# A change to a kernel

A Trainium2 kernel in raw Bass. Each change is traced through the code before it is run; then its result is given, and at the end why.

## The inputs

The reference program's inputs, by name, type and shape:

~~~text
L0_attn_x: float32 [1, 4096, 256]
L0_attn_W_in: float32 [4384, 256]
L0_attn_b_in: float32 [4384]
L0_attn_conv_w: float32 [2304, 4]
L0_attn_dt_bias: float32 [32]
L0_attn_A_log: float32 [32]
L0_attn_D: float32 [32]
L0_attn_norm_w: float32 [2048]
L0_attn_W_out: float32 [256, 2048]
L0_attn_b_out: float32 [256]
L0_ffn_w_gate: float32 [16, 256]
L0_ffn_w1_e: float32 [16, 128, 256]
L0_ffn_w3_e: float32 [16, 128, 256]
L0_ffn_w2_e: float32 [16, 256, 128]
L0_ffn_w1_s: float32 [256, 256]
L0_ffn_w3_s: float32 [256, 256]
L0_ffn_w2_s: float32 [256, 256]
L1_attn_Wq: float32 [256, 256]
L1_attn_gq: float32 [256]
L1_attn_bq: float32 [256]
L1_attn_Wk: float32 [256, 256]
L1_attn_gk: float32 [256]
L1_attn_bk: float32 [256]
L1_attn_Wv: float32 [256, 256]
L1_attn_gv: float32 [256]
L1_attn_bv: float32 [256]
L1_attn_Wp: float32 [256, 256]
L1_attn_bp: float32 [256]
L1_ffn_Wg: float32 [8, 256]
L1_ffn_W1: float32 [8, 512, 256]
L1_ffn_W2: float32 [8, 512, 256]
L1_ffn_W3: float32 [8, 256, 512]
~~~

## The kernel

This version passes the check below. Parts that the changes do not touch are left out, as marked.

~~~python
import numpy as np
import concourse.bass as bass
from concourse import mybir
from contextlib import ExitStack
F32 = mybir.dt.float32
I32 = mybir.dt.int32
ALU = mybir.AluOpType
ACT = mybir.ActivationFunctionType
AX = mybir.AxisListType
ds = bass.ds
P = 128
S, D = 4096, 256
# ... lines 13 to 15 left out
BIG = 4
GT = BIG * P
NG = T // BIG
# ... lines 19 to 24 left out
BLK = TB * P
NB = S // BLK
NQ = 4
HQ = H // NQ
CQ = CH // NQ
# ... lines 30 to 47 left out
SHARED_EARLY = 6
# ... lines 49 to 51 left out
class Step:
    def __init__(self, n):
        self.n = n
    def back(self, lag):
        return Step(self.n - lag)
    def inside(self, total):
        return 0 <= self.n < total
    def slot(self, ring):
        return self.n % ring
# ... lines 61 to 65 left out
def reached(eng, sem, step, ring=0, per=1):
    at = step.back(ring)
    if at.n >= 0:
        eng.wait_ge(sem, at.n * per + per)
def landed(eng, sems, step, ring=0):
    at = step.back(ring)
    if at.n >= 0:
        eng.wait_ge(sems[at.slot(len(sems))], at.rounds(len(sems)) * 16 + 16)
# ... lines 74 to 84 left out
def tokens(dram, t, n=1):
    return dram.rearrange("(t p) d -> p t d", p=P)[:, ds(t, n), :]
# ... lines 87 to 112 left out
        "before": sb("before", [P, P]),
# ... lines 114 to 130 left out
class Shared:
    def __init__(self, nc, ctx, sem, xnT, w13s, w2s, sh_dram):
        sb = lambda n, s, d=F32: ctx.enter_context(nc.sbuf_tensor("f_" + n, s, d))
        ps = lambda n: ctx.enter_context(nc.psum_tensor("f_" + n, [P, GT], F32))
# ... lines 135 to 137 left out
        self.h1, self.h3, self.d_ps = ps("h1"), ps("h3"), [ps("d0"), ps("d1")]
# ... lines 139 to 141 left out
    def up(self, pe, j):
        g, c = divmod(j, 2)
# ... lines 144 to 150 left out
    def down(self, pe, g):
        pe.wait_ge(self.s_hs, 2 * g + 2)
        for u in range(BIG):
            if u % 2 == 0 and g:
                pe.wait_ge(self.s_dk, 2 * g - 1 + u // 2)
            for c in range(FS // P):
                ins = self.nc.tensor.matmul(self.d_ps[u // 2][:, u % 2 * D:(u % 2 + 1) * D], self.hs[:, g % 2, c, u * P:(u + 1) * P],
# ... lines 158 to 167 left out
    def keep_down(self, act, g):
        if g >= 2:
            act.wait_ge(self.s_st[g % 2], g // 2 * 16)
        for half in range(2):
            act.wait_ge(self.s_dn, 2 * g + half + 1)
            self.nc.scalar.activation(self.out[:, g % 2, 2 * half:2 * half + 2, :].rearrange("p t d -> p (t d)"),
                                      self.d_ps[half][:], ACT.Copy).then_inc(self.s_dk, 1)
    def multiply(self, pool, j):
        g, c = divmod(j, 2)
# ... lines 177 to 181 left out
    def store(self, sp, g):
        sp.wait_ge(self.s_dk, 2 * g + 2)
        sp.dma_start(tokens(self.sh_dram, g * BIG, BIG), self.out[:, g % 2]).then_inc(self.s_st[g % 2], 16)
    def stored(self, sp):
        for n in range(2):
            sp.wait_ge(self.s_st[n], SHARED_EARLY // 2 * 16)
def norm_phase(nc, sem, tag, k, xs, x_dram, xnT, rows, w_small, small, ns, loads, blank, xn, s_row, bias_dt, u, z, s_weights):
    ctx = ExitStack()
    sb = lambda n, s, d=F32: ctx.enter_context(nc.sbuf_tensor(tag + n, s, d))
    ps = lambda n: ctx.enter_context(nc.psum_tensor(tag + n, [P, GT], F32))
    with ctx:
# ... lines 193 to 204 left out
        with nc.Block() as block:
            @block.sync
            def _(sp):
                for n in range(4):
                    sp.dma_start(xs[:, n * 8:n * 8 + 8, :], tokens(x_dram, n * 8, 8)).then_inc(s_x[n], 16)
                for load in loads:
                    load(sp)
                def step(s):
                    g = s.back(1)
                    if g.inside(NG):
                        reached(sp, s_xn, g)
                        sp.dma_start(tokens(rows, g.n * BIG, BIG), xn[:, g.slot(4)]).then_inc(s_row[g.slot(4)], 16)
                pipeline(NG, 1, step)
            @block.vector
            def _(dve):
                link = Chain(dve, s_small)
                def moments(part):
                    dve.wait_ge(s_x[part], 16)
                    for t in range(part * T // PARTS, (part + 1) * T // PARTS):
                        nc.vector.bn_stats(stats[:, t, :], xs[:, t, :]).then_inc(s_stats, 1)
# ... lines 225 to 240 left out
                def step(s):
                    if s.inside(NG):
# ... lines 243 to 247 left out
                        landed(dve, s_row, s, 4)
                        for u in range(BIG):
                            t = s.n * BIG + u
                            ins = nc.vector.tensor_scalar(xn[:, s.slot(4), u, :], xs[:, t, :], mean[:, t:t + 1],
                                                          rstd[:, t:t + 1], ALU.subtract, ALU.mult)
                        ins.then_inc(s_xn, 1)
                    q = s.back(LATE)
                    if q.inside(NG):
# ... lines 256 to 272 left out
            def _(act):
# ... lines 274 to 277 left out
                def step(s):
                    if s.n in (3, 5):
                        root((s.n + 1) // 2)
                    g = s.back(1)
                    if g.inside(NG):
# ... lines 283 to 286 left out
                    p = s.back(2)
                    if p.inside(NG):
                        reached(act, s_q, p, 2)
                        reached(act, s_p, p)
                        nc.scalar.activation(proj[:, p.slot(2), :], p_ps[:], ACT.Copy).then_inc(s_pc, 1)
# ... lines 292 to 296 left out
            def _(pe):
                def step(s):
                    if s.inside(NG):
                        reached(pe, s_tc, s, 1)
                        reached(pe, s_xn, s)
                        for u in range(BIG):
                            for c in range(KD):
                                ins = nc.tensor.transpose(t_ps[c][:, u * P:(u + 1) * P],
                                                          xn[:, s.slot(4), u, c * P:(c + 1) * P], k["ident"][:])
                        ins.then_inc(s_t, 1)
                    p = s.back(2)
                    if p.inside(NG):
# ... lines 309 to 314 left out
                    q = s.back(3)
                    if q.inside(NG):
                        reached(pe, s_qc, q, 1)
                        reached(pe, s_pc, q)
                        for u in range(BIG):
                            ins = nc.tensor.transpose(q_ps[:, u * P:(u + 1) * P],
                                                      proj[:, q.slot(2), u * P:(u + 1) * P], k["ident"][:])
                        ins.then_inc(s_q, 1)
                pipeline(NG, 3, step)
def ranks(nc, link, dst, src, n, buf):
    v = nc.vector
    for e in range(n):
        one = src[:, :, e:e + 1]
        if e + 1 < n:
            ins = v.tensor_tensor(buf[:, :, e + 1:, e], one.to_broadcast([P, T, n - 1 - e]), src[:, :, e + 1:], ALU.is_ge)
        if e:
            ins = v.tensor_tensor(buf[:, :, :e, e], one.to_broadcast([P, T, e]), src[:, :, :e], ALU.is_gt)
    link(ins)
    link(v.tensor_reduce(dst, buf[:], AX.X, ALU.add))
def route_phase(nc, sem, k, small, posi, pay, etab_i, decay, s_blank, s_row, shared):
    ctx = ExitStack()
    e_n, k_n, nt = E0, K0, NT0
# ... lines 337 to 339 left out
    ps = lambda n: ctx.enter_context(nc.psum_tensor("r0_" + n, [P, GT], F32))
    with ctx, Semaphores(nc, sem) as own:
# ... lines 342 to 362 left out
        with nc.Block() as block:
# ... lines 364 to 371 left out
                    nc.tensor.matmul(within[:, 0:W], k["before"][:], flat, start=True, stop=True)
# ... lines 373 to 388 left out
            def _(dve):
# ... lines 390 to 414 left out
                for j, dst in enumerate((r4, w4)):
                    link(v.tensor_tensor(dst, rank8[:, :, j * M:(j + 1) * M].unsqueeze(2).to_broadcast([P, T, GR0, M]),
# ... lines 417 to 453 left out
def decay_work(nc, ctx, sem, k, small, u, z, a_log, dt, tabs, acum_dram, eacum_dram, w_out, norm_col, s_sh, big,
               within, totals, side):
    sb = lambda n, s, d=F32: ctx.enter_context(nc.sbuf_tensor(n, s, d))
    ps = lambda n: ctx.enter_context(nc.psum_tensor(n, [P, GT], F32))
# ... lines 458 to 472 left out
    UPS = 2 * SHARED_EARLY
# ... lines 474 to 547 left out
    def sync(sp):
        for (d, s), sm in zip(big, s_big):
            sp.dma_start(d[:], s).then_inc(sm, 16)
        sp.wait_ge(s_far, 1)
        for b in range(1, VB):
            sp.dma_start(acum_dram.rearrange("t q b h l -> (t q) b h l")[:, b, :, 0:b * VW],
                         far[:, :, 0:b * VW].to_broadcast([P, HQ, b * VW])).then_inc(s_st, 16)
        for g in range(3):
            side.store(sp, g)
        for sm in s_big:
            sp.wait_ge(sm, 16)
        sp.wait_ge(s_rowc, 2)
        for b in range(VB):
            for g in range(T // BIG):
                sp.dma_start(acum_dram[g * BIG:(g + 1) * BIG, :, b, :, b * VW:P].rearrange("a q h l -> (a q) h l"),
                             rowsT[:, g, b * VW:P]).then_inc(s_st, 16)
        sp.wait_ge(s_rowe, 1)
        sp.dma_start(eacum_dram.rearrange("(g a) h l -> (a h) g l", a=BIG), rowsE).then_inc(s_st, 16)
        for g in range(3, SHARED_EARLY):
            side.store(sp, g)
        sp.wait_ge(s_st, 16 * (VB - 1 + VB * T // BIG + 1))
        side.stored(sp)
# ... lines 570 to 579 left out
def slots(body):
    for n in range(NB * NQ + DEPTH):
        def at(lag):
            i, q = divmod(n - lag, NQ)
            return (i, q) if 0 <= i < NB else None
        body(at(0), at(1), at(2))
def ssd_phase(nc, sem, k, xpad, w_proj, w_out, bias, conv, d_col, dt, tabs, acum_dram, eacum_dram, ss, mo_dram,
# ... lines 587 to 591 left out
    with ctx:
# ... lines 593 to 644 left out
        with nc.Block() as block:
            @block.sync
            def _(sp):
                def token_rows(i, t):
                    if i:
                        sp.wait_ge(s_scat[t], i * (K0 * 16))
                    row = tokens(rows, i * TB + t)
                    sp.dma_start(xrow[:, t, :, 0:D], row.to_broadcast([P, K0, D])).then_inc(s_row[t], 16)
                    sp.dma_start(xrow[:, t, :, D:RW].bitcast(I32), pay[:, i * TB + t]).then_inc(s_row[t], 16)
                def row_matrix(n):
                    if n >= NB * STEPS:
                        return
                    i, s = divmod(n, STEPS)
                    q, t = divmod(s, TB)
                    diag.wait(sp, i, s - 3)
                    for b in range(VB):
                        src = acum_dram[ds(i * TB + t, 1), q, b].rearrange("a h l -> (a h l)")
                        sp.dma_start(ar[b * VW:(b + 1) * VW, s % 4].rearrange("p h l -> p (h l)"),
                                     src.partition_broadcast(VW)).then_inc(s_ar[s % 4], 16)
                def body(w, u, v):
# ... lines 665 to 680 left out
                    for t in range(TB):
                        s = q * TB + t
                        off.wait(sp, i, s - 1)
                        src = rows_e[ds(i * TB + t, 1), q * HQ * P:(q + 1) * HQ * P]
                        sp.dma_start(er[:, t].rearrange("p h l -> p (h l)"),
                                     src.rearrange("a n -> (a n)").partition_broadcast(P)).then_inc(s_er[t], 16)
# ... lines 687 to 692 left out
            def _(pool):
# ... lines 694 to 729 left out
                def body(w, u, v):
                    if w:
                        i, q = w
                        for n in range(q * TB, q * TB + TB):
                            t, r = divmod(n, K0)
# ... lines 735 to 759 left out
            def _(act):
# ... lines 761 to 783 left out
                def square(i, q, t):
                    s = q * TB + t
                    gated.wait(act, i, s + 1)
                    src = gT[:, q % 2 * CQ:(q % 2 + 1) * CQ, t * P:(t + 1) * P]
                    if q:
                        summed.wait(act, i, s - 3)
                        a(sq[:, s % 2], src, ACT.Square).then_inc(squared.sem, 1)
                    else:
                        folded.wait(act, i, 0)
                        a(sqacc[:, t], src, ACT.Square).then_inc(squared.sem, 1)
# ... lines 794 to 803 left out
                def body(w, u, v):
# ... lines 805 to 823 left out
                    if v and v[1] == NQ - 1:
# ... lines 825 to 829 left out
                        act.dma_start(tokens(mo_dram, i * TB, TB), mo[:]).then_inc(s_mo, 16)
# ... lines 831 to 838 left out
            def _(dve):
# ... lines 840 to 896 left out
                def body(w, u, v):
# ... lines 898 to 901 left out
                    if u and u[1] == 0:
# ... lines 903 to 909 left out
                        src = tr[:, 0:BLK].rearrange("p (t c) -> p t c", t=TB)
                        turned.wait(dve, i, 1)
                        v_.tensor_tensor(gm[:], src, middle(k["upto"][:], TB), ALU.mult).then_inc(turn_kept.sem, 1)
                        turned.wait(dve, i, 2)
                        upd.wait(dve, i, 0)
                        v_.tensor_copy(btok[:], src).then_inc(turn_kept.sem, 1)
# ... lines 916 to 935 left out
            def _(pe):
# ... lines 937 to 972 left out
                def update(i, q, t):
                    s = q * TB + t
                    hddd.wait(pe, i, s + 1)
                    grown.wait(pe, i, s)
                    mm(up[:], btok[:, t, :], hdd[:, s % 2], start=True, stop=True).then_inc(upd.sem, 1)
                def inside(i, q, t):
                    s = q * TB + t
                    mixed.wait(pe, i, s + 1)
                    turn_kept.wait(pe, i, 2 + (q + 1) * CQ)
                    for h in range(HQ):
                        c = h // 2
                        half = slice(h % 2 * HP, (h % 2 + 1) * HP)
                        ins = mm(yt[s % 2][half, c * P:(c + 1) * P], hdt[:, q % 2, t, h * HP:(h + 1) * HP], ar[:, s % 4, h, :],
                                 start=False, stop=True, skip_group_check=True)
                    ins.then_inc(diag.sem, 1)
                def project_out(i, q, t):
                    s = q * TB + t
                    gated.wait(pe, i, s + 1)
                    if s == 0:
                        mok.wait(pe, i, 0)
                    for c in range(CQ):
                        cc = q * CQ + c
                        ins = mm(out_ps[:, t * D:(t + 1) * D], gT[:, q % 2 * CQ + c, t * P:(t + 1) * P], w_out[:, cc, :],
                                 start=s == 0 and c == 0, stop=cc == CH - 1, skip_group_check=True)
                    ins.then_inc(outd.sem, 1)
                def add_up(i):
                    folded.wait(pe, i, 2 * TB)
                    turn_kept.wait(pe, i + 1 if i + 1 < NB else i, 2 + CQ if i + 1 < NB else CC)
                    ss_kept.wait(pe, i, 0)
                    for t in range(TB):
                        ins = mm(tr[:, BLK + t:BLK + t + 1], sqf[:, t, :], k["ones"][:, 0:1], start=True, stop=True)
                    ins.then_inc(ss_done.sem, 1)
                def body(w, u, v):
                    soon, late = fresh(w[1]) if w else ([None] * 4, [])
                    if u and u[1] == 0:
                        turn(u[0], 0)
                    for c in range(CQ):
                        if u:
                            project_gate(*u, c)
                            if u[1] == 0 and c == 0:
                                turn(u[0], 1)
                        if soon[c] is not None:
                            project(w[0], soon[c])
                        if u:
                            if u[1] == 1 and c == 0:
                                ss_kept.wait(pe, u[0], 0)
                            turn(u[0], 2 + u[1] * CQ + c)
                    if w:
                        project(w[0], late[0])
                    if u:
                        from_state(*u, 0)
                        inside(*u, 0)
                        update(*u, 0)
                    if w:
                        project(w[0], late[1])
                    if v:
                        project_out(*v, 1)
                    if u:
                        from_state(*u, 1)
                        inside(*u, 1)
                        update(*u, 1)
                    if v and v[1] == NQ - 1:
                        add_up(v[0])
                    if u:
                        project_out(*u, 0)
                slots(body)
class Experts:
    def __init__(self, up, down, nu, nd, up_at, down_at):
        self.up, self.down, self.nu, self.nd, self.up_at, self.down_at = up, down, nu, nd, up_at, down_at
    def load(self, q, e, s):
        q.dma_start(self.up_at(e), self.up[:, :, e * self.nu:(e + 1) * self.nu]).then_inc(s, 16)
        q.dma_start(self.down_at(e, 0, self.nd), self.down[:, e * self.nd:(e + 1) * self.nd]).then_inc(s, 16)
def expert_phase(nc, sem, tag, k, rows, lists, by_slot, etab, experts, e_n, f, nt, y_dram, xnT, s_first=None, beside=None, s_yg=None, ahead=None):
    ctx = ExitStack()
    sb = lambda n, s, d=F32: ctx.enter_context(nc.sbuf_tensor(tag + n, s, d))
    ps = lambda n, w=GT: ctx.enter_context(nc.psum_tensor(tag + n, [P, w], F32))
    FC = f // P
    UB = max(1, 2 * f // GT)
    with ctx:
        sorted_rows = by_slot is not None
# ... lines 1053 to 1059 stand in the diff
        load = experts.load
        xgT = sb("xgT", [P, 2, KD, P])
        sil = sb("sil", [P, 2, f])
        hid = sb("hid", [P, 3, f])
        halves = not sorted_rows
        fixed = xnT[:, :, 0:KD * 2 * f].rearrange("p r (c w) -> p r c w", c=KD)
        y = sb("y", [P, YR, D])
        gate_of = lambda n: xg[:, n % XR, D:D + 1] if sorted_rows else gate[:, n:n + 1]
        slot_id, target = (sb("slot_id", [P, nt], I32), sb("target", [P, nt], I32)) if sorted_rows else (None, None)
        row_of = lambda n: (target if sorted_rows else aimed)[:, n:n + 1]
        s_slots, s_target = sem(f"{tag}slot_id_rows"), sem(f"{tag}targets")
        x_ps = ps("x_ps")
        u_ps = [[ps(f"u{r}{b}") for b in range(UB)] for r in range(2)]
        d_ps = [ps("d0"), ps("d1")]
        s_y = [sem.lasting(f"{tag}y_scattered{n}") for n in range(YR)]
        s_xt, s_xk, s_up, s_sil, s_hid, s_dn, s_wa, s_wd = (sem(tag + n) for n in (
            "x_turned", "x_kept", "up_done", "silu_done", "hidden", "down_done", "up_fixed_by_scalar", "up_fixed_by_vector"))
        s_yk = [sem(f"{tag}y_kept{n}") for n in range(2)]
        def y_kept(eng, n):
            if n >= 0:
                eng.wait_ge(s_yk[n % 2], n // 2 + 1)
        def reader(eng):
            numbers = {}
            def number(s):
                if s.inside(nt) and s.n not in numbers:
                    numbers[s.n] = eng.value_load(etab[0:1, ds(s.n, 1)], min_val=0, max_val=e_n - 1)
                return numbers.get(s.n)
            return number
        with nc.Block() as block:
            @block.sync
            def _(sp):
                def row_tile(n):
                    sp.dma_start(xg[:, n % XR, :], by_slot[n * P:(n + 1) * P, :]).then_inc(s_xg[n % XR], 16)
                if sorted_rows:
                    row_tile(0)
                    row_tile(1)
                    load(sp, 0, s_w)
                    for n in range(2, XR):
                        row_tile(n)
                    for n in range(1, e_n):
# ... lines 1100 to 1107 stand in the diff
                        y_half(sp, y_dram, beside.yg, h, s_yg)
                    return
                for n in range(held, e_n):
                    sp.wait_ge(s_w, 32 * n)
                    load(sp, n, s_w)
                sp.wait_ge(s_w, 32 * e_n)
            @block.gpsimd
            def _(pool):
                def gather(n):
                    pool.wait_ge(s_xt, n - XR + 1)
                    pool.wait_ge(s_xg[n % XR], n // XR * 16)
                    pool.indirect_dma_start(xg[:, n % XR, :], None, rows,
                                            bass.IndirectOffsetOnAxis(source[:, n:n + 1], 0)).then_inc(s_xg[n % XR], 16)
                def aim(n):
                    pool.wait_ge(s_xg[n % XR], n // XR * 16 + 16)
                    nc.gpsimd.tensor_tensor(target[:, n:n + 1], xg[:, n % XR, D + 1:RW].bitcast(I32), slot_id[:, n:n + 1],
                                            ALU.add).then_inc(s_target, 1)
                def add_rows(n):
                    y_kept(pool, n)
                    if n == 0:
                        pool.wait_ge(s_first, NG * 16)
                    else:
                        pool.wait_ge(s_y[(n - 1) % YR], (n - 1) // YR * 16 + 16)
                    pool.indirect_dma_start(y_dram, bass.IndirectOffsetOnAxis(row_of(n), 0), y[:, n % YR, :], None,
                                            bounds_check=S - 1, oob_is_err=False,
                                            compute_op=ALU.add).then_inc(s_y[n % YR], 16)
                def scatter(n):
                    y_kept(pool, n)
                    if sorted_rows:
                        pool.wait_ge(s_target, n + 1)
                    pool.indirect_dma_start(y_dram, bass.IndirectOffsetOnAxis(row_of(n), 0),
                                            y[:, n % YR, :], None).then_inc(s_y[n % YR], 16)
                if sorted_rows:
                    nc.gpsimd.iota(slot_id[:], pattern=[[P, nt]], base=0, channel_multiplier=1).then_inc(s_slots, 1)
                    pool.wait_ge(s_slots, 1)
                for n in range(nt + LAG):
                    if n < nt and sorted_rows:
                        aim(n)
                    elif XR <= n < nt:
                        gather(n)
                    if beside:
                        beside.add_bias(pool, n)
                    if n >= LAG:
                        (add_rows if adds else scatter)(n - LAG)
                for r in range(YR):
                    pool.wait_ge(s_y[r], len(range(r, nt, YR)) * 16)
            @block.scalar
            def _(act):
                def next_rows(n):
                    y_kept(act, n - XR)
                    act.wait_ge(s_target, n - XR + 1)
                    act.dma_start(xg[:, n % XR, :], by_slot[n * P:(n + 1) * P, :]).then_inc(s_xg[n % XR], 16)
                if beside:
                    beside.begin_scalar(act)
                number = reader(act)
                def step(s):
                    if s.inside(nt):
                        e = number(s)
                        act.wait_ge(s_w, e * 32 + 32)
                        reached(act, s_up, s, 2)
                        if halves:
# ... lines 1169 to 1184 stand in the diff
                pipeline(nt, 3, step)
            @block.vector
            def _(dve):
                v = nc.vector
                number = reader(dve)
                def step(s):
                    if s.inside(nt):
                        reached(dve, s_xt, s)
                        reached(dve, s_up, s, 2)
                        v.tensor_copy(xgT[:, s.slot(2)].rearrange("p c t -> p (c t)"), x_ps[:, 0:D]).then_inc(s_xk, 1)
                    if halves and s.inside(nt):
                        e = number(s)
                        dve.wait_ge(s_w, e * 32 + 32)
                        v.tensor_copy(fixed[:, s.slot(2), 1, :], experts.up_at(e, 1)).then_inc(s_wd, 1)
                    if beside:
                        beside.tile(dve, s.n)
                    a = s.back(1)
                    if a.inside(nt):
                        reached(dve, s_sil, a)
                        reached(dve, s_dn, a, 3)
                        second = u_ps[a.slot(2)][UB - 1][:, f * (2 - UB):f * (3 - UB)]
                        v.tensor_tensor(hid[:, a.slot(3), :], sil[:, a.slot(2), :], second, ALU.mult).then_inc(s_hid, 1)
# ... lines 1207 to 1216 stand in the diff
            @block.tensor
            def _(pe):
                number = reader(pe)
                def step(s):
                    if s.inside(nt):
                        reached(pe, s_xk, s, 1)
                        landed(pe, s_xg, s)
                        for c in range(KD):
                            ins = nc.tensor.transpose(x_ps[:, c * P:(c + 1) * P], xg[:, s.slot(XR), c * P:(c + 1) * P], k["ident"][:])
                        ins.then_inc(s_xt, 1)
                    a = s.back(1)
                    if a.inside(nt):
                        reached(pe, s_wa, a)
                        if halves:
                            reached(pe, s_wd, a)
                        reached(pe, s_xk, a)
                        reached(pe, s_hid, a, 2)
                        for b in range(2 * FC):
                            at = b * P % GT
                            for c in range(KD):
                                ins = nc.tensor.matmul(u_ps[a.slot(2)][b * P // GT][:, at:at + P],
                                                       fixed[:, a.slot(2), c, b * P:(b + 1) * P], xgT[:, a.slot(2), c, :],
                                                       start=c == 0, stop=c == KD - 1)
                        ins.then_inc(s_up, 1)
                    number(s.back(2))
                    d = s.back(3)
                    if d.inside(nt):
                        e = number(d)
                        pe.wait_ge(s_w, e * 32 + 32)
                        reached(pe, s_hid, d)
                        y_kept(pe, d.n - 2)
                        for c in range(FC):
                            ins = nc.tensor.matmul(d_ps[d.slot(2)][:, 0:D], hid[:, d.slot(3), c * P:(c + 1) * P],
                                                   experts.down_at(e, c * D, D), start=c == 0, stop=c == FC - 1)
                        ins.then_inc(s_dn, 1)
                pipeline(nt, 3, step)
class Join:
    def __init__(self, nc, ctx, sem, xs, x_dram, mo_dram, sh_dram, ss, b_out, w_small, loads, s_w1, room, yg):
        sb = lambda n, s, d=F32: ctx.enter_context(nc.sbuf_tensor("j_" + n, s, d))
        self.nc, self.xs, self.drams, self.ss, self.w_small, self.loads, self.s_w1 = (
            nc, xs, (x_dram, mo_dram, sh_dram), ss, w_small, loads, s_w1)
        self.b_out = b_out
        self.yg = yg
        self.rs = sb("rs", [P, T])
        self.mr, self.sr = (room[:, n * 2 * BIG * D:(n + 1) * 2 * BIG * D].rearrange("p (r t d) -> p r t d", r=2, t=BIG) for n in range(2))
# ... lines 1262 to 1278 stand in the diff
        self.nc.scalar.activation(self.rs[:], self.ss[:], ACT.Sqrt).then_inc(self.s_std, 1)
    def begin_vector(self, dve):
        v = self.nc.vector
        v.memset(self.w_small[:], 0.0).then_inc(self.s_z, 1)
        v.tensor_scalar(self.ss[:], self.ss[:], 1.0 / INTER, SSD_EPS, ALU.mult, ALU.add).then_inc(self.s_v, 1)
        dve.wait_ge(self.s_std, 1)
        v.reciprocal(self.ss[:], self.rs[:]).then_inc(self.s_rs, 1)
        dve.wait_ge(self.s_rs, 1)
    FIRST = 54
    def add_bias(self, pool, n):
        g, rest = divmod(n - self.FIRST + 4, 11)
        if rest or not 0 <= g < SHARED_EARLY:
            return
        pool.wait_ge(self.s_in[g % 2], (g // 2 + 1) * 48)
        self.nc.gpsimd.tensor_tensor(self.sr[:, g % 2], self.sr[:, g % 2], middle(self.b_out[:], BIG), ALU.add).then_inc(self.s_b, 1)
    def tile(self, dve, n):
        g, at = divmod(n - self.FIRST, 11)
        if not (0 <= g < NG and at < 2 * BIG):
            return
        v = self.nc.vector
        half, u = divmod(at, BIG)
        t = g * BIG + u
        x = self.xs[:, t, :]
        if half:
            dve.wait_ge(self.s_done, 2 * BIG * g + u + 1)
            v.tensor_tensor(x, x, self.sr[:, g % 2, u, :] if g < SHARED_EARLY else self.b_out[:], ALU.add).then_inc(self.s_done, 1)
        else:
            if g < SHARED_EARLY:
                dve.wait_ge(self.s_b, g + 1)
            else:
                dve.wait_ge(self.s_in[g % 2], SHARED_EARLY // 2 * 48 + 32)
            v.scalar_tensor_tensor(x, self.mr[:, g % 2, u, :], self.ss[:, t:t + 1], x, ALU.mult, ALU.add).then_inc(self.s_done, 1)
def y_groups(arena):
    return arena[:, 0:2 * BIG * K0 * D].rearrange("p (r t k d) -> p r t k d", r=2, t=BIG, k=K0)
def y_half(sp, y_dram, yg, h, s_yg):
    g, half = divmod(h, 2)
    by_token = y_dram[SPARE:SPARE + S * K0, :].rearrange("(s k) d -> s (k d)", k=K0)
    sp.dma_start(yg[:, g % 2, half * 2:half * 2 + 2].rearrange("p t k d -> p t (k d)"),
                 tokens(by_token, g * BIG + half * 2, 2)).then_inc(s_yg[h % 4], 16)
def bridge_phase(nc, sem, k, xs, y_dram, xnT, rows, w_small, w_qkv, w_p, bn_g, bn_b, bp, lists, etab, etab_dram, out, s_out, w13s, w2s, arena, s_yg, experts, ahead):
    ctx = ExitStack()
    sb = lambda n, s, d=F32: ctx.enter_context(nc.sbuf_tensor("b_" + n, s, d))
    R = 3 * KD
    UNITS = NG * R
    PER = 4
    SCALE = HD ** -0.5
    XN = 3
    e_n, k_n, nt = E1, K1, NT1
    with ctx:
        yg = y_groups(arena)
        work = arena[:, 0:2 * BIG * K0 * D]
        raw = arena[:, 2 * BIG * K0 * D:].rearrange("p (r s) -> p r s", r=R - KD)
        vt = work[:, 4096:4096 + 2 * KD * GT].rearrange("p (r u d) -> p r u d", r=2, u=BIG)
        xn = sb("xn", [P, XN, BIG, D])
        proj = sb("proj", [P, 2, GT])
        small = sb("small", [P, T, e_n])
        lst = sb("lstats", [P, T, 6])
        row_mv = sb("row_mv", [P, T, 2])
        mean, var = row_mv[:, :, 0], row_mv[:, :, 1]
        rstd, tmp, shift = (sb(n, [P, T]) for n in ("rstd", "tmp", "shift"))
        stats = sb("stats", [P, R, NG, 6])
        mv = sb("mv", [P, R, 2])
        std, a_s, a_b = sb("std", [P, R]), sb("a_s", [P, R]), sb("a_b", [P, R])
        norm_g, norm_b = sb("norm_g", [P, R]), sb("norm_b", [P, R])
        vv, weff, mask = sb("vv", [P, KD, P]), sb("weff", [P, KD, D]), sb("mask", [P, P])
        cmp = work[:, 4096:4096 + T * e_n * e_n].rearrange("p (t a b) -> p t a b", a=e_n, b=e_n)
        sel, wgt, rank, pos, rt, incl = (work[:, 6144 + n * T * e_n:6144 + (n + 1) * T * e_n].rearrange("p (t e) -> p t e", e=e_n)
                                         for n in range(6))
        row = sb("row", [P, T])
        ntf, endt, base = (sb(n, [P, e_n]) for n in ("ntf", "endt", "base"))
        nti = sb("nti", [P, e_n], I32)
        spare = xn[:].rearrange("p r t d -> p (r t d)")
        posf, gates = (spare[:, o * T * k_n:(o + 1) * T * k_n].rearrange("p (t q) -> p t q", q=k_n) for o in range(2))
        tokid = sb("tokid", [P, T], I32)
        ji, jf, ef = sb("ji", [P, 1], I32), sb("jf", [P, 1]), sb("ef", [P, 1])
        ecmp, etab_i = sb("ecmp", [P, e_n]), sb("etab_i", [P, 1], I32)
        tile_i = spare[:, 320:320 + T * k_n].bitcast(I32).rearrange("p (t q) -> p t q", q=k_n)
        tile_f, slot_f = (spare[:, o:o + T * k_n].rearrange("p (t q) -> p t q", q=k_n) for o in (384, 448))
        live = spare[:, 512:512 + nt]
        source, aimed, gate = lists
        EB, OWN = 8, 2
        pick = work[:, 0:2 * EB * P].rearrange("p (r e s) -> p r e s", r=2, e=EB)
        loads = [b.rearrange("p (e a j) -> p e a j", e=EB, a=2)
                 for b in (work[:, 2048:2048 + EB * 2 * nt], spare[:, 640:640 + EB * 2 * nt])]
# ... lines 1363 to 1369 left out
        left = range(SHARED_EARLY, NG)
# ... lines 1371 to 1400 left out
        def row_of(n):
            return divmod(n, R - KD) if n < NG * (R - KD) else (lambda g, c: (g, K + c))(*divmod(n - NG * (R - KD), KD))
# ... lines 1403 to 1405 left out
        with nc.Block() as block:
            @block.sync
            def _(sp):
                for g in range(NG):
# ... lines 1410 to 1414 left out
                    sp.dma_start(tokens(rows, g * BIG, BIG), xn[:, g % XN]).then_inc(s_row[g % XN], 16)
# ... lines 1416 to 1418 left out
                sp.dma_start(etab[:], etab_dram[0:nt].unsqueeze(0)).then_inc(s_etm, 16)
                for g in range(NG):
                    sp.wait_ge(s_xo, g + 1)
                    sp.dma_start(tokens(out, g * BIG, BIG), xs[:, g * BIG:(g + 1) * BIG, :]).then_inc(s_out, 16)
# ... lines 1423 to 1426 left out
            def _(pool):
                g_ = nc.gpsimd
                for h in range(2 * NG):
                    g, half = divmod(h, 2)
# ... lines 1431 to 1456 left out
                for n in range(BATCHES):
                    if n >= 2:
                        pool.wait_ge(s_tab, n - 1)
                    for x in range(OWN, EB):
                        t, q = divmod(n * EB + x, k_n)
# ... lines 1462 to 1468 left out
            def _(pe):
# ... lines 1470 to 1495 left out
                def step(s):
                    a = s.back(1)
                    if s.n == 2:
                        shared_down(1)
                    p = s.back(2)
                    if p.inside(NG):
# ... lines 1502 to 1511 left out
                    if a.inside(NG):
                        reached(pe, s_xn, a)
                        reached(pe, s_tc, a, 1)
                        for u in range(BIG):
                            for c in range(KD):
                                ins = nc.tensor.transpose(t_ps[c][:, u * P:(u + 1) * P],
                                                          xn[:, a.slot(XN), u, c * P:(c + 1) * P], k["ident"][:])
# ... lines 1519 to 1521 left out
                    if p.inside(NG):
                        reached(pe, s_pc2, p)
                        reached(pe, s_qc, p, 1)
                        for u in range(BIG):
                            ins = nc.tensor.transpose(q_ps[:, u * P:(u + 1) * P], proj[:, p.slot(2), u * P:(u + 1) * P], k["ident"][:])
# ... lines 1527 to 1535 left out
                def v_step(s):
# ... lines 1537 to 1550 left out
                    for x in range(EB):
                        ins = mm(table[:, 0:2 * nt], pick[:, m % 2, x, :], loads[m % 2][:, x].rearrange("p a j -> p (a j)"),
# ... lines 1553 to 1555 left out
                    for c in range(KD):
                        for u in range(BIG):
                            x = vt[:, s.slot(2), u, c * P:(c + 1) * P]
# ... lines 1559 to 1569 left out
                def o_step(s):
                    if s.inside(NG):
                        reached(pe, s_qk, s)
                        reached(pe, s_xo, s, 4)
                        for u in range(BIG):
                            for c in range(KD):
                                ins = mm(bank[2 * s.slot(4) + u // 2][:, u % 2 * D:(u % 2 + 1) * D], plane(Q + c, s.n)[:, u * P:(u + 1) * P],
# ... lines 1577 to 1580 left out
            def _(act):
# ... lines 1582 to 1589 left out
                def step(s):
                    p = s.back(2)
                    if p.inside(NG):
                        reached(act, s_p, p)
                        reached(act, s_q, p, 2)
                        ac(proj[:, p.slot(2), :], p_ps[:], ACT.Copy).then_inc(s_pc2, 1)
# ... lines 1596 to 1598 left out
                    a = s.back(1)
                    if a.inside(NG):
# ... lines 1601 to 1606 left out
                    if s.inside(NG):
# ... lines 1608 to 1612 left out
                        landed(act, s_row, s, XN)
                        for u in range(BIG):
                            t = s.n * BIG + u
                            ins = ac(xn[:, s.slot(XN), u, :], xs[:, t, :], ACT.Identity, bias=shift[:, t:t + 1], scale=rstd[:, t:t + 1])
# ... lines 1617 to 1635 left out
                def v_step(s):
                    reached(act, s_vt, s)
                    reached(act, s_vv, s, 2)
                    for b in range(2):
                        ins = ac(vt[:, s.slot(2), 2 * b:2 * b + 2, :].rearrange("p u d -> p (u d)"), v_ps[b][:], ACT.Copy)
# ... lines 1641 to 1663 left out
            def _(dve):
# ... lines 1665 to 1673 left out
                def add_shared(i):
                    g = left[i]
                    dve.wait_ge(s_fd, i + 1)
                    for h in range(2):
                        x = xs[:, g * BIG + 2 * h:g * BIG + 2 * h + 2, :].rearrange("p t d -> p (t d)")
# ... lines 1679 to 1689 left out
                def step(s):
                    if s.inside(NG):
# ... lines 1692 to 1700 left out
                        v.tensor_tensor(xs[:, at, :], xs[:, at, :], yg[:, s.n % 2, :, 0, :], ALU.add).then_inc(s_x, 1)
# ... lines 1702 to 1704 left out
                        for u in range(BIG):
                            t = s.n * BIG + u
                            ins = v.bn_stats(lst[:, t, :], xs[:, t, :])
# ... lines 1708 to 1718 left out
                    p = s.back(3)
                    if p.inside(NG):
# ... lines 1721 to 1725 left out
                    if s.inside(NG):
# ... lines 1727 to 1778 left out
                def load(m):
                    at = slice(m * EB // k_n, (m + 1) * EB // k_n)
                    half = lambda a: loads[m % 2][:, :, a, :].rearrange("p (t q) j -> p t q j", q=k_n)
                    wide = lambda ap: ap.unsqueeze(3).to_broadcast([P, EB // k_n, k_n, nt])
                    if m >= 2:
                        dve.wait_ge(s_tab, m - 1)
                    for x in range(OWN):
                        t, q = divmod(m * EB + x, k_n)
                        ins = v.tensor_scalar(pick[:, m % 2, x, :], slot_row[:], slot_f[:, t, q:q + 1], None, ALU.is_equal)
                    ins.then_inc(s_load, 1)
                    v.tensor_tensor(half(0), slot_row[:, 0:nt].unsqueeze(1).unsqueeze(1).to_broadcast([P, EB // k_n, k_n, nt]),
# ... lines 1790 to 1820 left out
                def add_bias(g):
                    part = xs[:, g * BIG:(g + 1) * BIG, :]
# ... lines 1823 to 1841 left out
                coef(v.tensor_scalar(live, table[:, 0:nt], 0.0, None, ALU.is_lt))
                v.tensor_scalar(aimed[:], table[:, 0:nt], float(S), None, ALU.add)
                v.tensor_copy(gate[:], table[:, nt:2 * nt])
                v.scalar_tensor_tensor(source[:], table[:, 0:nt], float(S), live, ALU.add, ALU.mult).then_inc(s_et, 1)
# ... lines 1846 to 1855 left out
                def o_step(s):
                    if 0 < s.n < NG:
                        product(s)
                    a = s.back(1)
                    if a.inside(NG):
# ... lines 1861 to 1864 left out
                        for h in range(2):
                            t = a.n * BIG + 2 * h
                            x = xs[:, t:t + 2, :].rearrange("p t d -> p (t d)")
                            ins = v.tensor_tensor(x, x, bank[2 * a.slot(4) + h][:], ALU.add)
                        ins.then_inc(s_xo, 1)
                pipeline(NG, 1, o_step)
def program(nc, x, w_proj, b_proj, b_dt, conv_w, dt_bias, a_log, d_col, norm_col, w_out, b_out,
            w_small0, w_dt, w13, w2, w13_s, w2_s, w_qkv, w_p, bn_g, bn_b, bp, w_gate1, w12, w3, out):
    dram = lambda n, s, d=F32: nc.dram_tensor(n, s, d, kind="Internal").ap()
# ... lines 1874 to 1880 left out
    with ExitStack() as top:
        sem = lambda n: top.enter_context(nc.semaphore(n))
        sb0 = lambda ctx: (lambda n, s, d=F32: ctx.enter_context(nc.sbuf_tensor(n, s, d)))
# ... lines 1884 to 1893 left out
        s_w0, s_w1, s_blank = sem("layer0_weights"), sem("layer1_weights"), sem("slots_blanked")
        s_sh, s_out = sem("shared_weights"), sem("stream_stored")
        with ExitStack() as ssd:
# ... lines 1897 to 1901 left out
            with ExitStack() as pre:
# ... lines 1903 to 1909 left out
                with ExitStack() as first:
                    sb = sb0(first)
                    xs = sb("xs0", [P, T, D])
                    wsm = sb("wsm0", [P, KD, P])
                    s_sm, s_z = sem("small0_weights"), sem("small0_zeroed")
# ... lines 1915 to 1919 left out
                    with nc.Block() as block:
                        @block.vector
                        def _(dve):
                            nc.vector.memset(wsm[:], 0.0).then_inc(s_z, 1)
# ... lines 1924 to 1928 left out
                        def _(sp):
                            sp.wait_ge(s_z, 1)
# ... lines 1931 to 1935 left out
                    loads = [lambda sp, d=d, s=s: sp.dma_start(d if isinstance(d, bass.AP) else d[:], s).then_inc(s_w0, 16)
                             for d, s in pairs]
                    loads += [lambda sp, d=d, s=s: sp.dma_start(d[:], s).then_inc(s_sh, 16)
                              for d, s in ((w13s, w13_s), (w2s, w2_s), (b_out_sb, row(b_out)))]
                    with Semaphores(nc, sem) as own:
                        norm_phase(nc, own, "n0_", k, xs, x, xnT, rows, wsm, small, SM0, loads, blank,
# ... lines 1942 to 1950 left out
        xs = sb0(top)("xs", [P, T, D])
# ... lines 1952 to 1976 left out
        with Semaphores(nc, sem) as own:
            expert_phase(nc, own, "e0_", k, None, None, by_slot0, etab0, experts0, E0, F0, NT0, y0, xnT, s_yg=s_yg,
                         beside=lambda ctx, own: Join(nc, ctx, own, xs, x, mo, shared_rows, ss, b_out_sb, wsm1, later, s_w1, room, y_groups(arena)))
        with Semaphores(nc, sem) as own:
            bridge_phase(nc, own, k, xs, y0, xnT, rows, wsm1, wqkv, wp, g_sb, b_sb, bp_sb, lists1, etab1, etabs[1], out, s_out, w13s, w2s,
# ... lines 1982 to 2021 left out
~~~

## The check

Each version is built for the chip and then run in the instruction-level simulator with its race detector on. The run must end, and the outputs must be finite and agree with the reference within bounds. A version can fail by a data race, a semaphore race, a deadlock, NaN or inf, wrong values, a read of memory that it has not written, or a refusal by the build. The simulator fills memory that was never written with NaN and refuses most reads of bytes that still belong to an earlier tile.

## Change 1, to the kernel above

~~~diff
--- before.py
+++ after.py
@@ -1053,7 +1053,8 @@
         adds = s_first is not None
         beside = beside(ctx, sem) if beside else None
         XR, LAG, YR = 12 if sorted_rows else 6, 3 if sorted_rows else 7, 6 if sorted_rows else 4
-        AHEAD = 7
+        AHEAD, BY_SP = 7, 24
+        by_scalar = lambda n: n % 2 == 0 and n >= (Join.FIRST if sorted_rows else 0)
         source, aimed, gate = lists or (None, None, None)
         xg, s_xg, s_w, held = ahead if ahead else (sb("xg", [P, XR, RW]), [sem.lasting(f"{tag}gathered{n}") for n in range(XR)],
                                                    sem(f"{tag}weights"), 0)
@@ -1100,8 +1101,12 @@
                         sp.wait_ge(s_w, 32 * n)
                         load(sp, n, s_w)
                     sp.wait_ge(s_w, 32 * e_n)
-                    if beside:
-                        beside.sync(sp)
+                    for n in range(BY_SP, nt):
+                        beside.sync(sp, n - BY_SP)
+                        y_kept(sp, n - XR)
+                        sp.wait_ge(s_target, n - XR + 1)
+                        row_tile(n)
+                    beside.landed(sp)
                     for r in range(YR):
                         sp.wait_ge(s_y[r], len(range(r, nt, YR)) * 16)
                     for h in range(4):
@@ -1169,16 +1174,16 @@
                             nc.scalar.activation(fixed[:, s.slot(2), 0, :], experts.up_at(e, 0), ACT.Copy).then_inc(s_wa, 1)
                         else:
                             nc.scalar.activation(fixed[:, s.slot(2)], experts.up_at(e), ACT.Copy).then_inc(s_wa, 1)
-                    if sorted_rows and XR <= s.n + AHEAD < nt:
+                    number(s.back(-1))
+                    if sorted_rows and XR <= s.n + AHEAD < BY_SP:
                         next_rows(s.n + AHEAD)
                     a = s.back(1)
                     if a.inside(nt):
                         reached(act, s_up, a)
                         reached(act, s_hid, a, 2)
                         nc.scalar.activation(sil[:, a.slot(2), :], u_ps[a.slot(2)][0][:, 0:f], ACT.Silu).then_inc(s_sil, 1)
-                    number(s.back(-1))
                     c = s.back(3)
-                    if c.inside(nt) and c.n % 2 == 0:
+                    if c.inside(nt) and by_scalar(c.n):
                         reached(act, s_dn, c)
                         landed(act, s_y, c, YR)
                         nc.scalar.activation(y[:, c.slot(YR), :], d_ps[0][:, 0:D], ACT.Copy, scale=gate_of(c.n)).then_inc(s_yk[0], 1)
@@ -1207,10 +1212,10 @@
                     if halves:
                         number(s.back(-1))
                     c = s.back(3)
-                    if c.inside(nt) and c.n % 2:
+                    if c.inside(nt) and not by_scalar(c.n):
                         reached(dve, s_dn, c)
                         landed(dve, s_y, c, YR)
-                        v.tensor_scalar(y[:, c.slot(YR), :], d_ps[1][:, 0:D], gate_of(c.n), None, ALU.mult).then_inc(s_yk[1], 1)
+                        v.tensor_scalar(y[:, c.slot(YR), :], d_ps[c.slot(2)][:, 0:D], gate_of(c.n), None, ALU.mult).then_inc(s_yk[c.slot(2)], 1)
                 if beside:
                     beside.begin_vector(dve)
                 pipeline(nt, 3, step)
@@ -1262,17 +1267,20 @@
         self.s_v, self.s_std, self.s_rs, self.s_z, self.s_done, self.s_b = (sem("j_" + n) for n in (
             "moment", "std", "rstd", "small_zeroed", "joined", "biased"))
         self.s_in = [sem(f"j_rows{n}") for n in range(2)]
-    def sync(self, sp):
-        for g in range(NG):
-            if g == 2:
-                sp.wait_ge(self.s_z, 1)
-                for d, s in self.loads:
-                    sp.dma_start(d, s).then_inc(self.s_w1, 16)
-            if g >= 2:
-                sp.wait_ge(self.s_done, (g - 1) * BIG * 2)
-            at = (self.xs[:, g * BIG:(g + 1) * BIG, :], self.mr[:, g % 2], self.sr[:, g % 2])
-            for dst, src in list(zip(at, self.drams))[0:3 if g < SHARED_EARLY else 2]:
-                sp.dma_start(dst, tokens(src, g * BIG, BIG)).then_inc(self.s_in[g % 2], 16)
+    def sync(self, sp, at):
+        g, rest = (at, 0) if at < 2 else divmod(at - 26, 11)
+        if at == 2:
+            sp.wait_ge(self.s_z, 1)
+            for d, s in self.loads:
+                sp.dma_start(d, s).then_inc(self.s_w1, 16)
+        if rest or not (at < 2 or 2 <= g < NG):
+            return
+        if g >= 2:
+            sp.wait_ge(self.s_done, (g - 1) * BIG * 2)
+        at = (self.xs[:, g * BIG:(g + 1) * BIG, :], self.mr[:, g % 2], self.sr[:, g % 2])
+        for dst, src in list(zip(at, self.drams))[0:3 if g < SHARED_EARLY else 2]:
+            sp.dma_start(dst, tokens(src, g * BIG, BIG)).then_inc(self.s_in[g % 2], 16)
+    def landed(self, sp):
         sp.wait_ge(self.s_w1, 16 * len(self.loads))
     def begin_scalar(self, act):
         act.wait_ge(self.s_v, 1)
~~~

### Trace

1. Hunks in order.
- Constants: `AHEAD, BY_SP = 7, 24`. `by_scalar(n)` is true for even n from `Join.FIRST` (54) in the sorted phase, and for every even n in the other.
- SP: the single `beside.sync(sp)` becomes a loop n = 24..nt-1 with `beside.sync(sp, n - 24)`, two waits and `row_tile(n)`, then `beside.landed(sp)`. It touches `xg` (12 slots), `s_xg`, `s_yk`, `s_target`, `s_in`, `s_done`, `s_w1`.
- ACT: `number(s.back(-1))` moves up. `next_rows` is limited to rows below 24. Keeping follows `by_scalar`.
- DVE: it keeps every tile ACT does not, from `d_ps[c.slot(2)]`, and increments `s_yk[c.slot(2)]`.
- `Join.sync` handles one group per call, and the `s_w1` wait moves to `landed`.

2. Are all rows loaded exactly once? SP issues 0..11 first. ACT runs `XR <= s.n + AHEAD < BY_SP`, so s.n = 5..16 gives rows 12..23. SP gives 24..nt-1. There is no gap and no double load.

3. Can row n overwrite `xg[:, n % 12]` too early? Readers of row n-12 are the PE transpose, the Pool `aim`, and the gate read when y is kept. SP does `y_kept(sp, n - XR)` and `sp.wait_ge(s_target, n - XR + 1)`.
For n = 24 that is `s_yk[0]` >= 7 and `s_target` >= 13. The keep of tile 12 is the gate reader itself. It waited `s_dn`, and down(12) follows up(12) and transpose(12) on PE through `s_hid` and `s_xk`. For n = 66 the tile is 54, kept by ACT, which also reads the gate and increments `s_yk[0]`. All readers are covered.

4. `s_xg[0]` now takes increments from SP (row 0), ACT (row 12) and SP (row 24). Two DMAs in flight on it would be unsound here, where each row waits for its own count, since the Trainium skill's DMA page says partial increments of two transfers can fill a count. Row 24 is issued only after tile 12 is kept, hence after PE's `landed(pe, s_xg, s)` saw 32. Row 12 was issued after tile 0 was kept. Only one DMA is in flight per slot.

5. `s_yk[0]` is now raised by two engines. DVE does n = 0, 2, ..., 52 (27 increments), and ACT does n = 54 onward. Could ACT's first increment arrive before DVE's 27th and satisfy a wait for 27? ACT at c = 54 does `reached(act, s_dn, c)`, so it needs `s_dn` >= 55. PE's down(54) first does `y_kept(pe, d.n - 2)` = `y_kept(52)`, `s_yk[0]` >= 27. DVE's last even increment therefore precedes ACT's first. `s_yk[1]` stays DVE only.

6. PSUM: `d_ps[0]` is read by DVE up to tile 52, then by ACT. PE writes it for tile c+2 only after `y_kept(c)`. ACT's read of 54 follows PE's write of 54, which follows DVE's read of 52. No two engines meet in that bank. A PSUM source for `tensor_scalar` is legal: it is one PSUM tensor input, with an SBUF pointer scalar.

7. The y slots are `c.slot(6)`. Tile 54 (ACT) reuses slot 0 after tile 48 (DVE). `landed(act, s_y, c, YR)` waits for tile 48's scatter, which had waited for its keep, so both hazards close. Pool's `y_kept(pool, n)` uses the same parity semaphore and count.

8. Does DVE keeping even tiles form a cycle? DVE step s needs `s_xt` (s), `s_sil` (s-1) and `s_dn` (s-3), from PE step s and ACT step s. PE step s needs `s_xk` (s-1), `s_hid` (s-3) and `y_kept(s-5)`, all from DVE steps up to s-1, and `s_wa` (s-1) from ACT step s-1. ACT at step s in 5..16 waits `y_kept(s - 5)`, kept in DVE step s-2. Its target count s-4 needs Pool aim of tile s-5. DVE step s-2 needs only ACT step s-2. Pool's `scatter` of c-6 happens in its iteration c-3, which needs row c-3, issued well before. There is no cycle.

9. `Join.sync` by hand. at = 0 and 1 give groups 0 and 1 with three DMAs each. at = 2 waits `s_z` and issues `loads`, then divmod(-24, 11) = (-3, 9) returns. at = 26 and 37 give g = 0 and 1 with rest 0, but `not (at < 2 or 2 <= g < NG)` returns. at = 48 gives g = 2, and at = 103 gives g = 7, which is n = 127. at = 114 would give g = 8 and return.
Does the loop reach n = 127? NT0 is in left-out lines. `tile` must run through step 54 + 77 + 7 = 138, while `c = s.back(3)` and `pipeline(nt, 3, step)` indicate a last step of nt+2; the passing join therefore indicates nt >= 136. Group 7 is reached.

10. Can SP stall on `s_done` and starve the rows that the join needs? For group g, SP is at n = 50 + 11g waiting `s_done` >= 8(g-1), reached in DVE step 61 + 11(g-2) = 39 + 11g. For g = 2 that is n = 72 waiting on step 61, and rows up to 71 are issued. For g = 7 it is n = 127 against step 116.
Pool's `add_bias` for g is in iteration n = 50 + 11g, after `aim(n)`. SP issues the group before that same row and waits for neither of Pool's two actions of that iteration. Its row wait is on tile n-12. DVE's join of g starts at 54 + 11g, and Pool's earlier iterations need issued rows, earlier group loads and keeps of earlier tiles. For g = 6, SP is at 116 and DVE at 120. No wait goes backward.

11. `mr`, `sr` and the counts: group g reuses slot g%2 after `s_done` >= 8(g-1), which covers all reads of g-2. Pool's bias add precedes those reads through `s_b`. Waits of 48, 96 and 144, then 176 for g = 6, match three DMAs for groups below 6 and two after. The previous group on the parity has landed before the next is issued.

12. Names: `Join` is defined later in the module but read when `expert_phase` runs, and `FIRST` is a class attribute. The method `landed` does not hide the global function inside other functions. In `sync`, `at` is rebound only after its last numeric use. `beside` is given in the printed sorted call. The non-sorted phase takes even/odd exactly as before.

13. The moved `number(s.back(-1))` loads tile s+1's expert before `next_rows`. Its cached value is used at the next step; the current `e` has already been used by the fixed copy, and `etab` is only read here. This introduces no new write order.

14. The tail: `s_w1` is waited in `landed`, before the `s_y` waits and `y_half`. The g = 7 wait of 48 on `s_done` remains. Where `room` lies is left out, but no access on it became earlier; the loads of groups 1 to 7 are later than before.

15. Nothing found leads to a fault. The riskiest new access is ACT taking over `d_ps[0]` and `s_yk[0]` from DVE at tile 54, closed by `y_kept(pe, d.n - 2)` before down(54). Next is SP's reload of `xg`, closed by `y_kept(sp, n - XR)` with the `s_target` wait. The remaining doubt is NT0 and the helpers out of print. The forecast is that this version passes.

Verdict before the run: it passes the check (chance of passing: 88 in 100).

### Result

The version passed the check.

## Why change 1 passed

A near version failed with a data race:

~~~text
RaceCondition: Single-core race (core 0)
WRITE(e0_xg) without proper synchronization with prior op READ(e0_xg) which is Pool instruction #752, but this WRITE is only synchronized with Pool instructions through #748. The current op is SDMA packets on HWDGE queue of SP (qSPDynamicHW) engines 0,1,2,3,4,5,6,7,8,9,10,11,12,13,14,15 (#821 on engine 0).
Prior Instruction I-20483 :  PL TensorTensor wait:S[e0_gathered0]>=32 out=[dt.int32@e0_target_set+12:[[143, 128], [1, 1]]] in=[dt.int32@e0_xg_set+257:[[3096, 128], [1, 1]], dt.int32@e0_slot_id_set+12:[[143, 128], [1, 1]]] op=AluOpType.add  update:S[e0_targets]++1
[cut]
~~~

From that version to this one:

~~~diff
--- before.py
+++ after.py
@@ -1105,4 +1105,5 @@
                         beside.sync(sp, n - BY_SP)
                         y_kept(sp, n - XR)
+                        sp.wait_ge(s_target, n - XR + 1)
                         row_tile(n)
                     beside.landed(sp)
~~~

The easiest break is the new reload of `xg` from SP's queue. Pool's `aim(n)` reads column `D + 1` of a slot, and the keep of tile n does not prove that read finished.

The near version had only `y_kept(sp, n - XR)`. Its message names the Pool TensorTensor that reads `e0_xg_set+257` and writes `e0_target_set+12` after `e0_gathered0` >= 32: tile 12, slot 0. The unordered write on `qSPDynamicHW` is therefore likely row 24.

`s_yk[0]` >= 7 shows that DVE kept tile 12. That keep waited `landed(dve, s_y, c, YR)`, the scatter of tile 6, which Pool issues in iteration 9. In the same step 15 DVE waited for ACT's Silu of tile 14, which follows `next_rows(22)` and its wait for `s_target` >= 11, so `aim(10)` is proven too. `aim(11)` and `aim(12)` stay unproven, which fits "only synchronized with Pool instructions through #748" against #752: `aim(10)`, `scatter(7)`, `aim(11)`, `scatter(8)` and `aim(12)` would be #748 to #752. That numbering is likely, not printed.

`sp.wait_ge(s_target, n - XR + 1)` asks for 13 at row 24. `aim(12)` itself raises `s_target` to 13. In the passing kernel ACT's `next_rows` carried the same pair of waits, and the change keeps both on SP.

The deciding rule is from the message: the overwrite must be synchronized with the prior reader. The code supplies that order.

On a chip. No chip run of this version is shown, and a pass in the simulator leaves that open.

The trace in hindsight. The forecast was right. Step 3 decided it, with `s_target` >= 13 beside `s_yk[0]` >= 7, though it did not say that the keep alone leaves `aim` open. Step 15 ranked this access second, behind the `d_ps[0]` handover.

Step 8 is false at "needs only ACT step s-2": that DVE step also waits on PE through `s_xt` and `s_dn`, and on a scatter through `s_y`. All are earlier, so no cycle follows. Its "all from DVE steps up to s-1" is also false for even tiles from 54, where `y_kept(s-5)` comes from ACT step s-2; that is earlier too.

Step 9 inferred nt >= 136 because NT0 is left out; the message's row pitch of 143 for `e0_slot_id` fits `[P, nt]` with nt = 143, so group 7 at n = 127 is reached. Step 14 rested on the left-out place of `room`; the pass shows no fault there in the simulator.

To carry over. When a ring's refill moves to another queue, check for each reader of the slot that the issuing queue's waits prove that reader complete, directly or through a chain; a later stage's semaphore may prove only an older instruction of that engine.
